# A change to a kernel

A Trainium2 kernel in Tile. Each change is traced through the code before it is run; then its result is given, and at the end why.

## The inputs

From the reference program:

~~~python
kernel_name = 'mk_xattn_ffn_d2_seqx_r8_1f17cd'
~~~

The reference program's inputs, by name, type and shape:

~~~text
x: float32 [8, 128, 512]
ctx_4096: float32 [8, 128, 512]
mask_1x1xSxS2_ff0: float32 [1, 1, 128, 128]
L0_xattn_Wq: float32 [512, 512]
L0_xattn_bq: float32 [512]
L0_xattn_Wk: float32 [512, 512]
L0_xattn_bk: float32 [512]
L0_ffn_W: float32 [512, 512]
L0_ffn_b: float32 [512]
L0_ffn_A: float32 [64, 512]
L0_ffn_B: float32 [512, 64]
L0_ffn_gate_w: float32 [4, 512]
L0_ffn_gate_b: float32 [4]
L1_xattn_q_proj_w: float32 [4096, 512]
L1_xattn_k_proj_w: float32 [1024, 512]
L1_xattn_v_proj_w: float32 [1024, 512]
L1_xattn_o_proj_w: float32 [512, 4096]
L1_xattn_q_norm_w: float32 [128]
L1_xattn_k_norm_w: float32 [128]
L1_ffn_gate_w: int32 [512, 1792]
L1_ffn_gate_z: int32 [4, 1792]
L1_ffn_gate_s: float32 [4, 1792]
L1_ffn_up_w: int32 [512, 1792]
L1_ffn_up_z: int32 [4, 1792]
L1_ffn_up_s: float32 [4, 1792]
L1_ffn_down_w: int32 [1792, 512]
L1_ffn_down_z: int32 [14, 512]
L1_ffn_down_s: float32 [14, 512]
~~~

## The kernel

This version passes the check below.

~~~python
import math
from contextlib import ExitStack, nullcontext
import concourse.bass as bass
import concourse.tile as tile
from concourse import mybir
from concourse.masks import make_identity
from concourse._compat import with_exitstack
F32 = mybir.dt.float32
F32R = mybir.dt.float32r
I32 = mybir.dt.int32
AF = mybir.ActivationFunctionType
ALU = mybir.AluOpType
AX = mybir.AxisListType
PSUM = bass.MemoryType.PSUM
P = 128
D = 512
KT = D // P
NB = 8
HB = 4
TOK = HB * P
NG = 8
NREP = 4
HD = 128
SQ = 32
NQ = P // SQ
IC = 1792
NI = IC // P
LN_EPS = 1e-5
RMS_EPS = 1e-5
def f32(ap):
    return ap.bitcast(F32)
@with_exitstack
def tile_layers(ctx: ExitStack, tc: tile.TileContext, t, out: bass.AP):
    nc = tc.nc
    def pool(stack, name, bufs, space=None):
        kw = {"space": space} if space is not None else {}
        return stack.enter_context(tc.tile_pool(name=name, bufs=bufs, reuse_waits="tile", **kw))
    const = pool(ctx, "const", 1)
    stage = pool(ctx, "stage", 3)
    small = pool(ctx, "small", 3)
    big = pool(ctx, "big", 2)
    dram = ctx.enter_context(tc.tile_pool(name="dram", bufs=1, space=bass.MemoryType.DRAM))
    ident = const.tile([P, P], F32, name="ident")
    make_identity(nc, ident)
    nhalf = const.tile([P, 16], F32, name="nhalf")
    nc.vector.memset(nhalf, -0.5)
    def split_pool(h, lo, src):
        nc.gpsimd.tensor_scalar(h, src, 1.0, 1.0, ALU.mult, ALU.mult)
        nc.gpsimd.tensor_tensor(lo, src, f32(h), ALU.subtract)
    def split_fast(h, lo, src):
        nc.scalar.copy(h, src)
        nc.vector.tensor_tensor(lo, src, f32(h), ALU.subtract)
    def load_split(dram_ap, h, lo, split, n=D):
        s = stage.tile([P, D], F32, name="wstage")
        nc.sync.dma_start(s[:, :n], dram_ap)
        split(h, lo, s[:, :n])
    def mm3(o, ah, al, bh, bl, start, stop):
        nc.tensor.matmul(o, ah, bl, start=start, stop=False)
        nc.tensor.matmul(o, ah, bh, start=False, stop=False)
        nc.tensor.matmul(o, al, bh, start=False, stop=stop)
    def layernorm_x(x):
        st = small.tile([P, 6], F32, name="bnst")
        nc.vector.bn_stats(st, x)
        mv = small.tile([P, 2], F32, name="mv")
        nc.vector.bn_aggr(mv, st)
        rstd = small.tile([P, 1], F32, name="rstd")
        nc.gpsimd.tensor_scalar(rstd, mv[:, 1:2], 1.0, LN_EPS, ALU.mult, ALU.add)
        nc.gpsimd.tensor_tensor(rstd, rstd, nhalf[:, 0:1], ALU.pow)
        xn = stage.tile([P, D], F32, name="xn", bufs=2)
        nc.vector.tensor_scalar(xn, x, mv[:, 0:1], rstd, ALU.subtract, ALU.mult)
        return xn
    def layernorm_t(xn, nh, nl, cols, ps_tr, extra=None, tag="tr"):
        tp = ps_tr.tile([P, KT, P], F32, name=tag)
        for k in range(KT):
            nc.tensor.transpose(tp[:, k, :], xn[:, k * P : (k + 1) * P], ident)
        nc.scalar.copy(nh[:, :, cols], tp)
        nc.vector.tensor_tensor(nl[:, :, cols], tp, f32(nh[:, :, cols]), ALU.subtract)
        if extra is not None:
            nc.scalar.copy(extra[:, :, cols], tp)
    def layernorm_T(hf, ps_tr, extra=None):
        nh = big.tile([P, KT, TOK], F32R, name="xnT_h")
        nl = big.tile([P, KT, TOK], F32R, name="xnT_l")
        for b in range(HB):
            layernorm_t(layernorm_x(xs[hf][:, b, :]), nh, nl, slice(b * P, (b + 1) * P), ps_tr, extra)
        return nh, nl
    xs = [const.tile([P, HB, D], F32, name=f"xs{hf}") for hf in range(2)]
    s0 = ctx.enter_context(ExitStack())
    cpool = pool(s0, "cpool", 1)
    kvp = pool(s0, "kvp", 2)
    w0 = pool(s0, "w0", 1)
    l0 = pool(s0, "l0", 1)
    cTh = [cpool.tile([P, KT, TOK], F32R, name=f"cT_h{hf}") for hf in range(2)]
    cTl = [cpool.tile([P, KT, TOK], F32R, name=f"cT_l{hf}") for hf in range(2)]
    def load_ctxT(hf, split):
        for k in range(KT):
            load_split(
                t["ctxT"][k * P : (k + 1) * P, hf * TOK : (hf + 1) * TOK],
                cTh[hf][:, k, :], cTl[hf][:, k, :], split,
            )
    ps_tr = pool(s0, "ps_tr", 2, PSUM)
    ps_s = pool(s0, "ps_s", 1, PSUM)
    ps_kv = pool(s0, "ps_kv", 3, PSUM)
    ps_mm = pool(s0, "ps_mm", 2, PSUM)
    wts = {}
    def tile_w0(nm):
        wts[nm] = tuple(
            w0.tile([P, KT, D], F32R, name=("wq0_" if nm == "WqT" else "wkf0_") + p) for p in "hl"
        )
    tile_w0("WqT")
    tile_w0("WkT")
    def load_w0(nm, split):
        h, lo = wts[nm]
        for k in range(KT):
            load_split(t[nm][k * P : (k + 1) * P, :], h[:, k, :], lo[:, k, :], split)
    bq_sb = w0.tile([P, KT], F32, name="bq_sb")
    bk_sb = w0.tile([P, KT], F32, name="bk_sb")
    b0 = w0.tile([P, D], F32, name="b0")
    gb = w0.tile([P, 4], F32, name="gb")
    ag = w0.tile([P, KT, P], F32, name="ag")
    bTh, bTl = (w0.tile([P, D], F32R, name=f"bT_{p}") for p in "hl")
    nc.vector.memset(ag[:, :, 68:128], 0.0)
    scale0 = 1.0 / math.sqrt(D)
    def proj_T(w, src, bias, dst):
        for j in range(KT):
            ps = ps_mm.tile([P, TOK], F32, name="mm")
            cols = slice(j * P, (j + 1) * P)
            for k in range(KT):
                mm3(
                    ps, w[0][:, k, cols], w[1][:, k, cols], src[0][:, k, :], src[1][:, k, :],
                    k == 0, k == KT - 1,
                )
            nc.scalar.activation(dst[:, j, :], ps, AF.Identity, bias=bias[:, j : j + 1])
    def layer0(hf):
        xt = xs[hf]
        xn = layernorm_T(hf, ps_tr)
        kT = l0.tile([P, KT, TOK], F32, name="k0T", bufs=2)
        proj_T(wts["WkT"], (cTh[hf], cTl[hf]), bk_sb, kT)
        yield
        qT = l0.tile([P, KT, TOK], F32, name="qx", bufs=2)
        proj_T(wts["WqT"], xn, bq_sb, qT)
        yield
        sp = ps_s.tile([P, HB, P], F32, name="s")
        for b in range(HB):
            cols = slice(b * P, (b + 1) * P)
            for j in range(KT):
                nc.tensor.matmul(
                    sp[:, b, :], qT[:, j, cols], kT[:, j, cols], start=(j == 0), stop=(j == KT - 1)
                )
        nm = small.tile([P, HB], F32, name="nm")
        nc.vector.tensor_reduce(nm, sp, AX.X, ALU.max, negate=True)
        nms = l0.tile([P, HB], F32, name="nms")
        nc.vector.tensor_scalar(nms, nm, scale0, None, ALU.mult)
        pr = l0.tile([P, HB, P], F32, name="p0")
        sm = small.tile([P, HB], F32, name="sm")
        for b in range(HB):
            nc.scalar.activation(
                pr[:, b, :], sp[:, b, :], AF.Exp, bias=nms[:, b : b + 1], scale=scale0,
                accum_out=sm[:, b : b + 1],
            )
        rs = small.tile([P, HB], F32, name="rs")
        nc.vector.reciprocal(rs, sm)
        yield
        tp = ps_tr.tile([P, HB, P], F32, name="tr")
        for b in range(HB):
            nc.tensor.transpose(tp[:, b, :], pr[:, b, :], ident)
        pTh = l0.tile([P, HB, P], F32R, name="p0T")
        pTl = l0.tile([P, HB, P], F32, name="p0").bitcast(F32R)
        nc.scalar.copy(pTh, tp)
        nc.vector.tensor_tensor(pTl, tp, f32(pTh), ALU.subtract)
        for b in range(HB):
            ch, cl = (l0.tile([P, D], F32R, name=f"cn_{p}", bufs=1) for p in "hl")
            load_split(t["ctx"][hf * HB + b], ch, cl, split_pool)
            ps = ps_mm.tile([P, D], F32, name="mm")
            mm3(ps, pTh[:, b, :], pTl[:, b, :], ch, cl, True, True)
            nc.vector.scalar_tensor_tensor(
                xt[:, b, :], ps, rs[:, b : b + 1], xt[:, b, :], ALU.mult, ALU.add
            )
        yield
        xf = l0.tile([P, KT, TOK], F32, name="qx", bufs=2)
        nh, nl = layernorm_T(hf, ps_tr, xf)
        for b in range(HB):
            nc.gpsimd.tensor_tensor(xt[:, b, :], xt[:, b, :], b0, ALU.add)
        yield
        agp = ps_s.tile([P, HB, P], F32, name="s")
        for b in range(HB):
            cols = slice(b * P, (b + 1) * P)
            for k in range(KT):
                nc.tensor.matmul(
                    agp[:, b, :], xf[:, k, cols], ag[:, k, :], start=(k == 0), stop=(k == KT - 1)
                )
        gs = l0.tile([P, HB, 4], F32, name="gs")
        nc.vector.tensor_tensor(
            gs, agp[:, :, 64:68], gb.unsqueeze(1).to_broadcast([P, HB, 4]), ALU.add
        )
        gm = l0.tile([P, HB], F32, name="gm")
        nc.vector.tensor_reduce(gm, gs, AX.X, ALU.max)
        ge = l0.tile([P, HB, 4], F32, name="ge")
        nc.vector.tensor_tensor(ge, gs, gm.unsqueeze(2).to_broadcast([P, HB, 4]), ALU.subtract)
        nc.scalar.activation(ge, ge, AF.Exp)
        gsum = l0.tile([P, HB], F32, name="gsum")
        nc.vector.tensor_reduce(gsum, ge, AX.X, ALU.add)
        nc.vector.reciprocal(gsum, gsum)
        nc.vector.tensor_tensor(ge, ge, gsum.unsqueeze(2).to_broadcast([P, HB, 4]), ALU.mult)
        top = l0.tile([P, HB], F32, name="top")
        nc.vector.tensor_reduce(top, ge, AX.X, ALU.max)
        rtop = l0.tile([P, HB], F32, name="rtop")
        nc.vector.reciprocal(rtop, top)
        fac = l0.tile([P, HB, 4], F32, name="fac")
        nc.vector.tensor_tensor(fac[:, :, 0], top, rtop, ALU.mult)
        hi = l0.tile([P, HB, 4], F32, name="ghi")
        lo_ = l0.tile([P, HB, 4], F32, name="glo")
        nc.vector.tensor_copy(hi[:, :, 3], gs[:, :, 3])
        nc.vector.tensor_tensor(hi[:, :, 2], gs[:, :, 2], gs[:, :, 3], ALU.max)
        nc.vector.tensor_tensor(hi[:, :, 1], gs[:, :, 1], hi[:, :, 2], ALU.max)
        nc.vector.tensor_copy(lo_[:, :, 1], gs[:, :, 0])
        nc.vector.tensor_tensor(lo_[:, :, 2], gs[:, :, 1], lo_[:, :, 1], ALU.max)
        nc.vector.tensor_tensor(lo_[:, :, 3], gs[:, :, 2], lo_[:, :, 2], ALU.max)
        nc.vector.tensor_tensor(fac[:, :, 1:4], hi[:, :, 1:4], lo_[:, :, 1:4], ALU.is_gt)
        nc.vector.tensor_tensor(
            fac[:, :, 1:4], fac[:, :, 1:4], fac[:, :, 0:1].to_broadcast([P, HB, 3]), ALU.mult
        )
        hm = l0.tile([P, HB, P], F32, name="p0")
        for j, (a, z) in enumerate(((0, 8), (8, 16), (16, 32), (32, 64))):
            nc.vector.tensor_tensor(
                hm[:, :, 64 + a : 64 + z], agp[:, :, a:z], fac[:, :, j : j + 1].to_broadcast([P, HB, z - a]),
                ALU.mult,
            )
        nc.scalar.copy(hm[:, :, 0:64].bitcast(F32R), hm[:, :, 64:128])
        nc.vector.tensor_tensor(
            hm[:, :, 64:128].bitcast(F32R), hm[:, :, 64:128], hm[:, :, 0:64], ALU.subtract
        )
        yield
        tp = ps_tr.tile([P, HB, P], F32, name="tr")
        for b in range(HB):
            nc.tensor.transpose(tp[:, b, :], hm[:, b, :], ident)
        hmT = l0.tile([P, HB, P], F32R, name="p0T")
        nc.scalar.copy(hmT, tp)
        wh, wl = wts["WT"]
        for b in range(HB):
            cols = slice(b * P, (b + 1) * P)
            ps = ps_mm.tile([P, D], F32, name="mm")
            for k in range(KT):
                mm3(ps, nh[:, k, cols], nl[:, k, cols], wh[:, k, :], wl[:, k, :], k == 0, False)
            nc.tensor.matmul(ps, hmT[:, b, :], bTl, start=False, stop=False)
            nc.tensor.matmul(ps, hmT[:, b, :], bTh, start=False, stop=True)
            nc.vector.tensor_tensor(xt[:, b, :], ps, xt[:, b, :], ALU.add)
    wk_st, cT_st = (l0.tile([P, KT, TOK], F32, name="qx", bufs=2) for _ in range(2))
    wq_st = l0.tile([P, KT, TOK], F32, name="k0T", bufs=2)
    for k in range(KT):
        rows = slice(k * P, (k + 1) * P)
        nc.sync.dma_start(cT_st[:, k, :], t["ctxT"][rows, 0:TOK])
        nc.sync.dma_start(wk_st[:, k, :], t["WkT"][rows, :])
    for b in range(HB):
        nc.sync.dma_start(xs[0][:, b, :], t["x"][b])
    nc.sync.dma_start(bk_sb, t["bk"])
    nc.sync.dma_start(bq_sb, t["bq"])
    for k in range(KT):
        nc.sync.dma_start(wq_st[:, k, :], t["WqT"][k * P : (k + 1) * P, :])
    h, lo = wts["WkT"]
    for k in range(KT):
        split_fast(cTh[0][:, k, :], cTl[0][:, k, :], cT_st[:, k, :])
        split_fast(h[:, k, :], lo[:, k, :], wk_st[:, k, :])
    h, lo = wts["WqT"]
    for k in range(KT):
        (split_pool if k > 1 else split_fast)(h[:, k, :], lo[:, k, :], wq_st[:, k, :])
    A, B = layer0(0), layer0(1)
    next(A)
    load_ctxT(1, split_pool)
    for b in range(HB):
        nc.sync.dma_start(xs[1][:, b, :], t["x"][HB + b])
    nc.sync.dma_start(b0, t["ffn_b"].to_broadcast([P, D]))
    nc.sync.dma_start(gb, t["gate_b"].to_broadcast([P, 4]))
    nc.sync.dma_start(ag[:, :, 0:64], t["AT"].rearrange("(k p) r -> p k r", p=P))
    nc.sync.dma_start(ag[:, :, 64:68], t["gwT"].rearrange("(k p) r -> p k r", p=P))
    bs = stage.tile([P, D], F32, name="wstage")
    nc.sync.dma_start(bs[0:64, :], t["BT"])
    nc.sync.dma_start(bs[64:128, :], t["BT"])
    split_pool(bTh, bTl, bs)
    next(B)
    next(A)
    tile_w0("WT")
    load_w0("WT", split_pool)
    next(B)
    done = False
    order = [A, B]
    while order:
        for it in list(order):
            try:
                next(it)
            except StopIteration:
                order.remove(it)
    def rms_factor(ssq, n, kind):
        ms = small.tile([P, 4], F32, name="ms" + kind)
        nc.gpsimd.tensor_scalar(ms[:, :n], ssq, 1.0 / HD, RMS_EPS, ALU.mult, ALU.add)
        r = small.tile([P, 4], F32, name="rr" + kind)
        nc.gpsimd.tensor_tensor(r[:, :n], ms[:, :n], nhalf[:, :n], ALU.pow)
        return r
    wqn = const.tile([P, HD], F32, name="wqn")
    wkn = const.tile([P, HD], F32, name="wkn")
    nc.sync.dma_start(wqn, t["qnw"].to_broadcast([P, HD]))
    nc.sync.dma_start(wkn, t["knw"].to_broadcast([P, HD]))
    nc.vector.scalar_tensor_tensor(wkn, wkn, 1.0 / math.sqrt(HD), wqn, ALU.mult, ALU.mult)
    kT_d, v_d = {}, {}
    for g in range(NG):
        for hf in range(2):
            kT_d[g, hf] = dram.tile([P, NQ, HB * SQ], F32, name=f"kT_d{g}_{hf}")
            v_d[g, hf] = dram.tile([2, P, HB * HD], F32, name=f"v_d{g}_{hf}")
    def kv_group(g):
        wst = kvp.tile([P, KT, 2 * HD], F32, name="wkv", bufs=1)
        nc.sync.dma_start(wst, t["kvT"][g].rearrange("(k p) n -> p k n", p=P))
        wh, wl = (kvp.tile([P, KT, 2 * HD], F32R, name=f"wkv_{p}") for p in "hl")
        for k in range(KT):
            split_fast(wh[:, k, :], wl[:, k, :], wst[:, k, :])
        for hf in range(2):
            kn = kvp.tile([P, HB, HD], F32, name="kn", bufs=1)
            vh = kvp.tile([P, HB, HD], F32R, name="vh")
            vl = kvp.tile([P, HB, HD], F32R, name="vl")
            for b0_ in (0, 2):
                ps = ps_kv.tile([P, 2, 2 * HD], F32, name="kv")
                for i in range(2):
                    cols = slice((b0_ + i) * P, (b0_ + i + 1) * P)
                    for k in range(KT):
                        mm3(
                            ps[:, i, :], cTh[hf][:, k, cols], cTl[hf][:, k, cols], wh[:, k, :], wl[:, k, :],
                            k == 0, k == KT - 1,
                        )
                ssq = small.tile([P, 2], F32, name="kssq")
                for i in range(2):
                    junk = small.tile([P, HD], F32, name="junk", bufs=2)
                    nc.scalar.activation(junk, ps[:, i, 0:HD], AF.Square, accum_out=ssq[:, i : i + 1])
                bs = slice(b0_, b0_ + 2)
                nc.scalar.copy(vh[:, bs, :], ps[:, :, HD:])
                nc.vector.tensor_tensor(vl[:, bs, :], ps[:, :, HD:], f32(vh[:, bs, :]), ALU.subtract)
                rk = rms_factor(ssq, 2, "k")
                for i in range(2):
                    nc.vector.scalar_tensor_tensor(
                        kn[:, b0_ + i, :], ps[:, i, 0:HD], rk[:, i : i + 1], wkn, ALU.mult, ALU.mult
                    )
            nc.sync.dma_start(v_d[g, hf][0], f32(vh).rearrange("p b d -> p (b d)"))
            nc.sync.dma_start(v_d[g, hf][1], f32(vl).rearrange("p b d -> p (b d)"))
            kb = kvp.tile([P, NQ, HB, SQ], F32, name="kT", bufs=1)
            nc.vector.transpose(
                kb.rearrange("p j b a -> p b j a"), kn.rearrange("p b (j c) -> p b j c", c=SQ)
            )
            nc.sync.dma_start(kT_d[g, hf], kb.rearrange("p j b a -> p j (b a)"))
    for g in range(NG):
        kv_group(g)
    s0.close()
    mask_sb = const.tile([P, P], F32, name="mask_sb")
    sg_sb = const.tile([P, NI, KT], F32, name="sg_sb")
    su_sb = const.tile([P, NI, KT], F32, name="su_sb")
    sd_sb = const.tile([P, KT, NI], F32, name="sd_sb")
    nc.sync.dma_start(mask_sb, t["mask"])
    nc.sync.dma_start(sg_sb, t["gsT"].rearrange("(c p) g -> p c g", p=P))
    nc.sync.dma_start(su_sb, t["usT"].rearrange("(c p) g -> p c g", p=P))
    nc.sync.dma_start(sd_sb, t["dsT"].rearrange("(c p) g -> p c g", p=P))
    NE = 3
    LAG = 3
    fth = pool(ctx, "fth", NE)
    l1s = ctx.enter_context(ExitStack())
    pwo = pool(l1s, "pwo", 6)
    pv = pool(l1s, "pv", 3)
    pat = pool(l1s, "pat", 2)
    pk = pool(l1s, "pk", 3)
    wk = pool(l1s, "wk", 2)
    pst = pool(l1s, "pst", 5)
    pwq = pool(l1s, "pwq", 7)
    pp = l1s.enter_context(ExitStack())
    ps_tr = pool(pp, "ps_tr1", 2, PSUM)
    ps_s = pool(pp, "ps_s1", 2, PSUM)
    ps_o = pool(pp, "ps_o", 2, PSUM)
    ps_q = pool(pp, "ps_q", 2, PSUM)
    blocks = [(g, hf) for g in range(NG - 2) for hf in range(2)]
    blocks += [(NG - 2, 0), (NG - 1, 0), (NG - 1, 1), (NG - 2, 1)]
    wsets, wset = [], []
    for j, (g, hf) in enumerate(blocks):
        if j == 0 or blocks[j - 1][0] != g:
            wsets.append((g, HB * j))
        wset.append(len(wsets) - 1)
    NU = NG * NB
    INT0 = 12
    FILL = {61:3,62:4,63:7,64:4,65:12}
    wq, wo, kTt, vht, vlt = ({} for _ in range(5))
    qs, rqs, qTs, prs, pTs, aTs = ({} for _ in range(6))
    staged = {}
    def load_dma(kind, v, k):
        g = wsets[v][0]
        w = staged[kind, v, k] = pst.tile([P, D], F32, name="wst")
        if kind == "q":
            src = t["qpT"][k * P : (k + 1) * P, g * D : (g + 1) * D]
        else:
            src = t["opT"][(g * NREP + k) * HD : (g * NREP + k + 1) * HD, :]
        nc.sync.dma_start(w, src)
    def load_cut(kind, v, k):
        h, lo = ((pwq if kind == "q" else pwo).tile([P, D], F32R, name=f"w{kind}_{p}") for p in "hl")
        (split_pool if v else split_fast)(h, lo, staged.pop((kind, v, k)))
        (wq if kind == "q" else wo)[v, k] = (h, lo)
    def kv_load(g, hf):
        queue = nc.scalar if (g, hf) == blocks[0] else nc.sync
        kTt[g, hf] = pk.tile([P, NQ, HB, SQ], F32, name="kT")
        for k in range(NQ):
            queue.dma_start(
                kTt[g, hf][k * SQ : (k + 1) * SQ].rearrange("p i b a -> p i (b a)"),
                kT_d[g, hf][:, k, :].rearrange("(i c) e -> c i e", c=SQ),
            )
        for i, (d, p) in enumerate(((vht, "h"), (vlt, "l"))):
            d[g, hf] = pv.tile([P, HB, HD], F32R, name=f"v{p}")
            queue.dma_start(f32(d[g, hf]).rearrange("p b d -> p (b d)"), v_d[g, hf][i])
    def q_stage(u):
        j, i = divmod(u, HB)
        v, cols = wset[j], slice(i * P, (i + 1) * P)
        nh, nl = xn1[blocks[j][1]]
        ps = ps_q.tile([P, D], F32, name="mm")
        for k in range(KT):
            mm3(ps, nh[:, k, cols], nl[:, k, cols], *wq[v, k], k == 0, k == KT - 1)
        q = wk.tile([P, D], F32, name="q")
        nc.scalar.copy(q, ps)
        ssq = small.tile([P, NREP], F32, name="qssq")
        for r in range(NREP):
            junk = wk.tile([P, HD], F32, name="junkq", bufs=2)
            nc.scalar.activation(
                junk, ps[:, r * HD : (r + 1) * HD], AF.Square, accum_out=ssq[:, r : r + 1]
            )
        qs[u] = q
        rqs[u] = rms_factor(ssq, NREP, "q")
    def qT_stage(u):
        tp = ps_tr.tile([P, NREP, P], F32, name="tr")
        for r in range(NREP):
            nc.tensor.transpose(tp[:, r, :], qs[u][:, r * HD : (r + 1) * HD], ident)
        qTs[u] = wk.tile([P, NREP, P], F32, name="qT", bufs=9)
        nc.scalar.copy(qTs[u], tp)
    last_s = [None]
    def s_stage(u):
        j, i = divmod(u, HB)
        sp = ps_s.tile([P, NREP, P], F32, name="s")
        for r in range(NREP):
            last_s[0] = nc.tensor.matmul(
                sp[:, r, :], qTs[u][:, r, :], kTt[blocks[j]][:, :, i, :], start=True, stop=True
            )
        for r in range(NREP):
            nc.vector.scalar_tensor_tensor(
                sp[:, r, :], sp[:, r, :], rqs[u][:, r : r + 1], mask_sb, ALU.mult, ALU.add
            )
        nm = small.tile([P, NREP], F32, name="nm")
        nc.vector.tensor_reduce(nm, sp, AX.X, ALU.max, negate=True)
        pr = pat.tile([P, NREP, P], F32, name="pr", bufs=3)
        sm = small.tile([P, NREP], F32, name="sm")
        for r in range(NREP):
            nc.scalar.activation(
                pr[:, r, :], sp[:, r, :], AF.Exp, bias=nm[:, r : r + 1], accum_out=sm[:, r : r + 1]
            )
        rs = small.tile([P, NREP], F32, name="rs")
        nc.vector.reciprocal(rs, sm)
        nc.gpsimd.tensor_tensor(pr, pr, rs.unsqueeze(2).to_broadcast([P, NREP, P]), ALU.mult)
        prs[u] = pr
    def pT_stage(u):
        tp = ps_tr.tile([P, NREP, P], F32, name="tr")
        for r in range(NREP):
            nc.tensor.transpose(tp[:, r, :], prs[u][:, r, :], ident)
        ph, pl = (pat.tile([P, NREP, P], F32R, name=f"pT_{p}") for p in "hl")
        nc.scalar.copy(ph, tp)
        nc.vector.tensor_tensor(pl, tp, f32(ph), ALU.subtract)
        pTs[u] = (ph, pl)
    def av_stage(u):
        j, i = divmod(u, HB)
        av = ps_o.tile([P, NREP, P], F32, name="o")
        mm3(av, vht[blocks[j]][:, i, :], vlt[blocks[j]][:, i, :], *pTs[u], True, True)
        ah, al = (pat.tile([P, NREP, P], F32R, name=f"aT_{p}") for p in "hl")
        nc.scalar.copy(ah, av)
        nc.vector.tensor_tensor(al, av, f32(ah), ALU.subtract)
        aTs[u] = (ah, al)
    def o_stage(u):
        j, i = divmod(u, HB)
        hf = blocks[j][1]
        ah, al = aTs[u]
        po = ps_o.tile([P, D], F32, name="o")
        for r in range(NREP):
            mm3(po, ah[:, r, :], al[:, r, :], *wo[wset[j], r], r == 0, r == NREP - 1)
        nc.vector.tensor_tensor(xs[hf][:, i, :], po, xs[hf][:, i, :], ALU.add)
    wint = {
        (m, c): dram.tile([P, D], F32, name=f"wint_{m}{c}") for m in ("gate", "up", "down") for c in range(NI)
    }
    def int_dma(m, c):
        wi, zi = (
            wk.tile([P, NREP, P], F32, name="qT", bufs=9).bitcast(I32).rearrange("p r c -> p (r c)")
            for _ in range(2)
        )
        staged[m, c] = (wi, zi)
        if m == "down":
            nc.sync.dma_start(wi, t["down_w"][c * P : (c + 1) * P, :])
            nc.sync.dma_start(zi, t["down_z"][c : c + 1, :].to_broadcast([P, D]))
        else:
            cols = slice(c * P, (c + 1) * P)
            nc.sync.dma_start(
                wi.rearrange("p (g c) -> p g c", c=P), t[m + "_w"][:, cols].rearrange("(g p) c -> p g c", p=P)
            )
            nc.sync.dma_start(
                zi.rearrange("p (g c) -> p g c", c=P), t[m + "_z"][:, cols].unsqueeze(0).to_broadcast([P, KT, P])
            )
    def int_sub(m, c):
        wi, zi = staged.pop((m, c))
        nc.vector.tensor_tensor(wi.bitcast(F32R), wi, zi, ALU.subtract)
        nc.sync.dma_start(wint[m, c], wi.bitcast(F32))
    early, et = {}, {}
    def spare(p):
        return pwq.tile([P, D], F32R, name=f"wq_{p}")
    def early_w(m, c):
        et[m, c] = spare("h" if m == "gate" else "l")
        nc.sync.dma_start(f32(et[m, c]), wint[m, c])
    def early_unit(m, g, c):
        if n >= NU - 1 and g % 2:
            ps = ps_s.tile([P, NREP, P], F32, name="s").rearrange("p r c -> p (r c)")
        else:
            ps = ps_q.tile([P, D], F32, name="mm")
        nh, nl = xn2[0]
        w = et[m, c][:, g * P : (g + 1) * P]
        nc.tensor.matmul(ps, w, nl[:, g, :], start=True, stop=False)
        nc.tensor.matmul(ps, w, nh[:, g, :], start=False, stop=True)
        s = (sg_sb if m == "gate" else su_sb)[:, c, g : g + 1]
        if g % 2 == 0:
            et[m, c, g] = wk.tile([P, NREP, P], F32, name="qT", bufs=9).rearrange("p r c -> p (r c)")
            nc.scalar.activation(et[m, c, g], ps, AF.Copy, scale=s)
        else:
            d = et[m, c, g - 1]
            if (m, g) in (("gate",3),("up",3)):
                a2 = wk.tile([P, NREP, P], F32, name="qT", bufs=9).rearrange("p r c -> p (r c)")
                nc.scalar.activation(a2, ps, AF.Copy, scale=s)
                nc.gpsimd.tensor_tensor(d, d, a2, ALU.add)
            else:
                nc.vector.scalar_tensor_tensor(d, ps, s, d, ALU.mult, ALU.add)
        if g == 3:
            nc.gpsimd.tensor_tensor(et[m, c, 0], et[m, c, 0], et[m, c, 2], ALU.add)
            if m == "gate":
                th = early[c] = fth.tile([P, TOK], F32, name="the")
                nc.scalar.activation(th, et[m, c, 0], AF.Tanh, scale=0.5)
                nc.vector.scalar_tensor_tensor(th, th, 1.0, et[m, c, 0], ALU.add, ALU.mult)
            else:
                th = early[c]
                nc.vector.scalar_tensor_tensor(th, th, 0.5, et[m, c, 0], ALU.mult, ALU.mult)
    tasks = {}
    def at(n, fn, *a):
        tasks.setdefault(n, []).append((fn, a))
    for v, (g, u0) in enumerate(wsets):
        for k in range(KT):
            at(u0 - 10 + k, load_dma, "q", v, k)
            at(u0 - 8 + k, load_cut, "q", v, k)
            at(u0 - 6 + k, load_dma, "o", v, k)
            at(u0 - 4 + k, load_cut, "o", v, k)
    for j, (g, hf) in enumerate(blocks):
        at(HB * j - 5, kv_load, g, hf)
    for i in range(3 * NI):
        m, c = ("gate", "up", "down")[i % 3], i // 3
        at(INT0 + i, int_dma, m, c)
        at(INT0 + 2 + i, int_sub, m, c)
    EW0 = min(FILL) - 2
    for c in range(NE):
        for m in ("gate", "up"):
            at(EW0 + c, early_w, m, c)
    fill = [(m, g, c) for c in range(NE) for m in ("gate", "up") for g in range(KT)]
    def filler(n, k):
        m = FILL.get(n, 0)
        for _ in range(m * (k + 1) // 6 - m * k // 6):
            if fill:
                early_unit(*fill.pop(0))
    xn2, xnb = {}, {}
    norms = {}
    for b in range(NB):
        norms[NU - (3 if b < HB else 1) * HB + b % HB] = b
    xn1 = [layernorm_T(hf, ps_tr) for hf in range(2)]
    for n in range(-10, NU + 3):
        for k, (fn, off) in enumerate((
            (qT_stage, 2), (s_stage, 1), (pT_stage, 0), (q_stage, 3), (av_stage, 0), (o_stage, -1)
        )):
            if 0 <= n + off < NU:
                hold = fn is q_stage and -1 <= n < 1
                with tc.issue_after(last_s[0].ins) if hold else nullcontext():
                    fn(n + off)
            filler(n, k)
        for fn, a in tasks.get(n, []):
            fn(*a)
        for b in [b for u, b in norms.items() if u == n - (4 if b < HB else 2)]:
            hf, i = divmod(b, HB)
            if i == 0:
                xn2[hf] = tuple(big.tile([P, KT, TOK], F32R, name=f"xnT_{p}") for p in "hl")
            layernorm_t(xnb[b], *xn2[hf], slice(i * P, (i + 1) * P), ps_q, tag="mm")
        b = norms.get(n - 1)
        if b is not None:
            xnb[b] = layernorm_x(xs[b // HB][:, b % HB, :])
    l1s.close()
    fh = pool(ctx, "fh", LAG)
    fa = pool(ctx, "fa", 1)
    fp = pool(ctx, "fp", 2)
    fw = pool(ctx, "fw", 3)
    ps_f = pool(ctx, "ps_f", 4, PSUM)
    acc = fa.tile([P, KT, 2, TOK], F32, name="acc")
    def weights(m, c):
        wf = fw.tile([P, D], F32R, name=f"wf_{m}")
        nc.sync.dma_start(f32(wf), wint[m, c])
        return wf
    def unit(eng, wf, g, rhs, s, dst, first, hs=(0, 1)):
        ps = ps_f.tile([P, 2, TOK], F32, name="f")
        w = wf[:, g * P : (g + 1) * P]
        for hf in hs:
            rh, rl = rhs(hf)
            nc.tensor.matmul(ps[:, hf, :], w, rl, start=True, stop=False)
            nc.tensor.matmul(ps[:, hf, :], w, rh, start=False, stop=True)
        sl = slice(hs[0], hs[-1] + 1)
        ps, dst = ps[:, sl, :], dst[:, sl, :]
        if first:
            nc.scalar.activation(dst, ps, AF.Copy, scale=s)
        elif eng == "A":
            a2 = fa.tile([P, 2, TOK], F32, name="tmp", bufs=2)[:, sl, :]
            nc.scalar.activation(a2, ps, AF.Copy, scale=s)
            nc.gpsimd.tensor_tensor(dst, dst, a2, ALU.add)
        else:
            nc.vector.scalar_tensor_tensor(dst, ps, s, dst, ALU.mult, ALU.add)
    def late(c):
        return nc.vector if c == ORDER[-1] else nc.gpsimd
    hts, wfs, gu, ths = {}, {}, {}, {}
    def up_unit(m, g, c):
        s_sb = sg_sb if m == "gate" else su_sb
        if g == 0:
            wfs[m] = weights(m, c)
        if g % 2 == 0:
            gu[m, g] = fp.tile([P, 2, TOK], F32, name=f"{m}{g}", bufs=2)
        unit(
            "V", wfs[m], g, lambda hf: (xn2[hf][0][:, g, :], xn2[hf][1][:, g, :]),
            s_sb[:, c, g : g + 1], gu[m, g - g % 2], g % 2 == 0, (1,) if c < NE else (0, 1),
        )
    def part(ap, c):
        return ap[:, 1:, :] if c < NE else ap
    def merge(m, c):
        a, b = (part(gu[m, g], c) for g in (0, 2))
        late(c).tensor_tensor(a, a, b, ALU.add)
    def silu(c):
        ga = part(gu["gate", 0], c)
        ths[c] = fh.tile([P, 2, TOK], F32, name="th", bufs=3)
        th = part(ths[c], c)
        nc.scalar.activation(th, ga, AF.Silu)
    def gated(c):
        th = ths.pop(c)
        tp = part(th, c)
        nc.vector.tensor_tensor(tp, tp, part(gu["up", 0], c), ALU.mult)
        hh, hl = (fh.tile([P, 2, TOK], F32R, name=f"h_{p}") for p in "hl")
        if c < NE and c != ORDER[-1]:
            nc.scalar.copy(hh[:, 0, :], early[c])
        nc.scalar.copy(part(hh, c), tp)
        hts[c] = (th, hh, hl)
    def rest(c):
        th, hh, hl = hts[c]
        if c < NE and c != ORDER[-1]:
            late(c).tensor_tensor(hl[:, 0, :], early[c], f32(hh[:, 0, :]), ALU.subtract)
        late(c).tensor_tensor(part(hl, c), part(th, c), part(f32(hh), c), ALU.subtract)
    def on_act(c):
        i = ORDER.index(c)
        return (1,3) if i==11 else (3,)
    def down_unit(o, c, hs=None, eng=None):
        if o == 0 and hs != (1,):
            wfs["down", c] = weights("down", c)
        hh, hl = first_h if hs == (0,) else hts[c][1:]
        if eng is None:
            eng = "A" if o in on_act(c) else "V"
        unit(
            eng, wfs["down", c], o, lambda hf: (hh[:, hf, :], hl[:, hf, :]),
            sd_sb[:, o, c : c + 1], acc[:, o], c == ORDER[0], hs or (0, 1),
        )
    first_h = []
    def first_half():
        c = ORDER[-1]
        first_h.extend(fh.tile([P, 1, TOK], F32R, name=f"h1_{p}", bufs=1) for p in "hl")
        nc.scalar.copy(first_h[0][:, 0, :], early[c])
        nc.gpsimd.tensor_tensor(first_h[1][:, 0, :], early[c], f32(first_h[0][:, 0, :]), ALU.subtract)
    ORDER = [3,0,4,1,5]+list(range(6,14))+[2]
    for i in range(NI - NE):
        O_ = [NE + i] + list(range(NE))[i * NE // (NI - NE) : (i + 1) * NE // (NI - NE)]
    DOWN = {i: (i - LAG,) for i in range(LAG, NI + LAG)}
    def emit(seq, i):
        c = ORDER[i] if i < NI else NI
        for it in seq.split():
            k, j = it[0], it[1:]
            if k in "gu" and c < NI:
                m = "gate" if k == "g" else "up"
                merge(m, c) if j == "m" else up_unit(m, int(j), c)
            elif k == "a":
                down_unit(int(j), ORDER[-1], (0,), AE[int(j)])
            elif k == "d":
                for p in DOWN.get(i, ()):
                    down_unit(int(j), ORDER[p])
            elif k in "SHL" and c < NI:
                {"S": silu, "H": gated, "L": rest}[k](c)
    AE, BE = "VAVA", "VAVA"
    for i in range(NI - 1):
        if i == NI - 3:
            first_half()
        emit("g0 d0 g2 g1 u0 g3 gm d1 u2 u1 d3 d2 u3 um S H L", i)
    with tc.manual_schedule(engines={mybir.EngineType.DVE}):
        emit("g0 d0 a0 g2 g1 a1 u0 g3 gm a2 u2 u1 S a3 u3 um H d1 L d3 d2", NI - 1)
        for i in range(NI, NI + LAG - 1):
            emit("d0 d1 d2 d3", i)
        for o in range(KT):
            down_unit(o, ORDER[-1], (1,), BE[o])
        for hf in range(2):
            xt = xs[hf]
            for b in range(0, HB, 2):
                tp = ps_f.tile([P, 2, TOK], F32, name="f")
                for i in range(2):
                    cols = slice((b + i) * P, (b + i + 1) * P)
                    for o in range(KT):
                        nc.tensor.transpose(tp[:, i, o * P : (o + 1) * P], acc[:, o, hf, cols], ident)
                for i in range(2):
                    nc.vector.tensor_tensor(xt[:, b + i, :], tp[:, i, :], xt[:, b + i, :], ALU.add)
                    nc.sync.dma_start(out[hf * HB + b + i], xt[:, b + i, :])
def kernel(**inputs):
    import numpy as np
    import concourse.bacc as bacc
    from concourse.bass_utils import run_bass_kernel_spmd
    g = {k: np.asarray(v) for k, v in inputs.items()}
    kp = g["L1_xattn_k_proj_w"].T.reshape(D, NG, HD)
    vp = g["L1_xattn_v_proj_w"].T.reshape(D, NG, HD)
    lay = {
        "x": g["x"],
        "ctx": g["ctx_4096"],
        "ctxT": g["ctx_4096"].reshape(NB * P, D).T,
        "mask": g["mask_1x1xSxS2_ff0"].reshape(P, P),
        "WqT": g["L0_xattn_Wq"].T,
        "WkT": g["L0_xattn_Wk"].T,
        "bq": g["L0_xattn_bq"].reshape(KT, P).T,
        "bk": g["L0_xattn_bk"].reshape(KT, P).T,
        "WT": g["L0_ffn_W"].T,
        "ffn_b": g["L0_ffn_b"].reshape(1, D),
        "AT": g["L0_ffn_A"].T,
        "BT": g["L0_ffn_B"].T,
        "gwT": g["L0_ffn_gate_w"].T,
        "gate_b": g["L0_ffn_gate_b"].reshape(1, 4),
        "qpT": g["L1_xattn_q_proj_w"].T,
        "kvT": np.concatenate([kp, vp], axis=2).transpose(1, 0, 2),
        "opT": g["L1_xattn_o_proj_w"].T,
        "qnw": g["L1_xattn_q_norm_w"].reshape(1, HD),
        "knw": g["L1_xattn_k_norm_w"].reshape(1, HD),
        "gate_w": g["L1_ffn_gate_w"],
        "gate_z": g["L1_ffn_gate_z"],
        "gsT": g["L1_ffn_gate_s"].T,
        "up_w": g["L1_ffn_up_w"],
        "up_z": g["L1_ffn_up_z"],
        "usT": g["L1_ffn_up_s"].T,
        "down_w": g["L1_ffn_down_w"],
        "down_z": g["L1_ffn_down_z"],
        "dsT": g["L1_ffn_down_s"].T,
    }
    lay = {k: np.ascontiguousarray(v) for k, v in lay.items()}
    nc = bacc.Bacc("TRN2", target_bir_lowering=False, num_devices=1)
    aps, arrays = {}, {}
    for k, a in lay.items():
        arrays[f"in_{k}"] = a
        aps[k] = nc.dram_tensor(f"in_{k}", a.shape, mybir.dt.from_np(a.dtype), kind="ExternalInput").ap()
    o = nc.dram_tensor("out_0", (NB, P, D), F32, kind="ExternalOutput").ap()
    with tile.TileContext(nc, schedule_with_timeline_sim=True) as tc:
        tile_layers(tc, aps, o)
    r = run_bass_kernel_spmd(nc, [arrays], core_ids=[0])
    return r.results[0]["out_0"]
~~~

## The check

Each version is built for the chip and then run in the instruction-level simulator with its race detector on. The run must end, and the outputs must be finite and agree with the reference within bounds. A version can fail by a data race, a semaphore race, a deadlock, NaN or inf, wrong values, a read of memory that it has not written, or a refusal by the build. The simulator fills memory that was never written with NaN and refuses most reads of bytes that still belong to an earlier tile. Tile gives a tile its slot at its first write; tiles of one tag take their slots in the order in which the code first writes them, while other ready work may be reordered; a deadlock over slots is found when the kernel is built.

## Change 1, to the kernel above

~~~diff
--- before.py
+++ after.py
@@ -345,12 +345,12 @@
             nc.sync.dma_start(kT_d[g, hf], kb.rearrange("p j b a -> p j (b a)"))
     for g in range(NG):
         kv_group(g)
+        if g == NG - 3:
+            xn1 = [layernorm_T(hf, ps_tr) for hf in range(2)]
     s0.close()
-    mask_sb = const.tile([P, P], F32, name="mask_sb")
     sg_sb = const.tile([P, NI, KT], F32, name="sg_sb")
     su_sb = const.tile([P, NI, KT], F32, name="su_sb")
     sd_sb = const.tile([P, KT, NI], F32, name="sd_sb")
-    nc.sync.dma_start(mask_sb, t["mask"])
     nc.sync.dma_start(sg_sb, t["gsT"].rearrange("(c p) g -> p c g", p=P))
     nc.sync.dma_start(su_sb, t["usT"].rearrange("(c p) g -> p c g", p=P))
     nc.sync.dma_start(sd_sb, t["dsT"].rearrange("(c p) g -> p c g", p=P))
@@ -365,6 +365,9 @@
     wk = pool(l1s, "wk", 2)
     pst = pool(l1s, "pst", 5)
     pwq = pool(l1s, "pwq", 7)
+    mask_sb = wk.tile([P, NQ, P], F32, name="mask_sb", bufs=1)
+    for r in range(NREP):
+        nc.sync.dma_start(mask_sb[r * SQ : (r + 1) * SQ], t["mask"].rearrange("(i a) c -> a i c", a=SQ))
     pp = l1s.enter_context(ExitStack())
     ps_tr = pool(pp, "ps_tr1", 2, PSUM)
     ps_s = pool(pp, "ps_s1", 2, PSUM)
@@ -379,9 +382,9 @@
         wset.append(len(wsets) - 1)
     NU = NG * NB
     INT0 = 12
-    FILL = {61:3,62:4,63:7,64:4,65:12}
+    FILL = {60: 3, 61: 4, 62: 7, 63: 4, 64: 12}
     wq, wo, kTt, vht, vlt = ({} for _ in range(5))
-    qs, rqs, qTs, prs, pTs, aTs = ({} for _ in range(6))
+    qps, qss, rqs, qbs, q_d, qTs, sps, nms, sms, prs, tps, pTs, avs, aTs, pos = ({} for _ in range(15))
     staged = {}
     def load_dma(kind, v, k):
         g = wsets[v][0]
@@ -406,83 +409,104 @@
         for i, (d, p) in enumerate(((vht, "h"), (vlt, "l"))):
             d[g, hf] = pv.tile([P, HB, HD], F32R, name=f"v{p}")
             queue.dma_start(f32(d[g, hf]).rearrange("p b d -> p (b d)"), v_d[g, hf][i])
-    def q_stage(u):
+    def q_mm(u, ks):
         j, i = divmod(u, HB)
         v, cols = wset[j], slice(i * P, (i + 1) * P)
         nh, nl = xn1[blocks[j][1]]
-        ps = ps_q.tile([P, D], F32, name="mm")
-        for k in range(KT):
-            mm3(ps, nh[:, k, cols], nl[:, k, cols], *wq[v, k], k == 0, k == KT - 1)
-        q = wk.tile([P, D], F32, name="q")
-        nc.scalar.copy(q, ps)
-        ssq = small.tile([P, NREP], F32, name="qssq")
+        if ks[0] == 0:
+            qps[u] = ps_q.tile([P, D], F32, name="mm")
+        for k in ks:
+            mm3(qps[u], nh[:, k, cols], nl[:, k, cols], *wq[v, k], k == 0, k == KT - 1)
+    def q_ssq(u):
+        ssq = qss[u] = small.tile([P, NREP], F32, name="qssq")
         for r in range(NREP):
             junk = wk.tile([P, HD], F32, name="junkq", bufs=2)
             nc.scalar.activation(
-                junk, ps[:, r * HD : (r + 1) * HD], AF.Square, accum_out=ssq[:, r : r + 1]
-            )
-        qs[u] = q
-        rqs[u] = rms_factor(ssq, NREP, "q")
-    def qT_stage(u):
-        tp = ps_tr.tile([P, NREP, P], F32, name="tr")
-        for r in range(NREP):
-            nc.tensor.transpose(tp[:, r, :], qs[u][:, r * HD : (r + 1) * HD], ident)
-        qTs[u] = wk.tile([P, NREP, P], F32, name="qT", bufs=9)
-        nc.scalar.copy(qTs[u], tp)
-    last_s = [None]
-    def s_stage(u):
+                junk, qps[u][:, r * HD : (r + 1) * HD], AF.Square, accum_out=ssq[:, r : r + 1]
+            )
+    def q_rms(u):
+        rqs[u] = rms_factor(qss.pop(u), NREP, "q")
+    def q_turn(u):
+        q = wk.tile([P, NREP, HD], F32, name="q", bufs=1)
+        nc.vector.tensor_tensor(
+            q, qps.pop(u).rearrange("p (r d) -> p r d", d=HD),
+            rqs.pop(u).unsqueeze(2).to_broadcast([P, NREP, HD]), ALU.mult,
+        )
+        qb = qbs[u] = wk.tile([P, NQ, NREP, SQ], F32, name="qb")
+        nc.vector.transpose(
+            qb.rearrange("p j r a -> p r j a"), q.rearrange("p r (j c) -> p r j c", c=SQ)
+        )
+    def q_write(u):
+        q_d[u] = dram.tile([P, NQ, NREP * SQ], F32, name=f"q_d{u}")
+        nc.sync.dma_start(q_d[u], qbs.pop(u).rearrange("p j r a -> p j (r a)"))
+    def q_read(u):
+        qTs[u] = wk.tile([P, NQ, NREP * SQ], F32, name="qT", bufs=10)
+        for j in range(NQ):
+            nc.sync.dma_start(
+                qTs[u][j * SQ : (j + 1) * SQ], q_d[u][:, j, :].rearrange("(i c) e -> c i e", c=SQ)
+            )
+    def s_mm(u):
         j, i = divmod(u, HB)
-        sp = ps_s.tile([P, NREP, P], F32, name="s")
-        for r in range(NREP):
-            last_s[0] = nc.tensor.matmul(
+        sp = sps[u] = ps_s.tile([P, NQ, P], F32, name="s")
+        for r in range(NQ):
+            nc.tensor.matmul(
                 sp[:, r, :], qTs[u][:, r, :], kTt[blocks[j]][:, :, i, :], start=True, stop=True
             )
-        for r in range(NREP):
-            nc.vector.scalar_tensor_tensor(
-                sp[:, r, :], sp[:, r, :], rqs[u][:, r : r + 1], mask_sb, ALU.mult, ALU.add
-            )
-        nm = small.tile([P, NREP], F32, name="nm")
-        nc.vector.tensor_reduce(nm, sp, AX.X, ALU.max, negate=True)
-        pr = pat.tile([P, NREP, P], F32, name="pr", bufs=3)
-        sm = small.tile([P, NREP], F32, name="sm")
-        for r in range(NREP):
+    def s_max(u):
+        sp = sps[u]
+        nc.vector.tensor_tensor(sp, sp, mask_sb, ALU.add)
+        nms[u] = small.tile([P, NQ], F32, name="nm")
+        nc.vector.tensor_reduce(nms[u], sp, AX.X, ALU.max, negate=True)
+    def s_exp(u):
+        pr = prs[u] = pat.tile([P, NQ, P], F32, name="pr", bufs=3)
+        sm = sms[u] = small.tile([P, NQ], F32, name="sm")
+        for r in range(NQ):
             nc.scalar.activation(
-                pr[:, r, :], sp[:, r, :], AF.Exp, bias=nm[:, r : r + 1], accum_out=sm[:, r : r + 1]
-            )
-        rs = small.tile([P, NREP], F32, name="rs")
-        nc.vector.reciprocal(rs, sm)
-        nc.gpsimd.tensor_tensor(pr, pr, rs.unsqueeze(2).to_broadcast([P, NREP, P]), ALU.mult)
-        prs[u] = pr
-    def pT_stage(u):
-        tp = ps_tr.tile([P, NREP, P], F32, name="tr")
-        for r in range(NREP):
+                pr[:, r, :], sps[u][:, r, :], AF.Exp, bias=nms[u][:, r : r + 1], accum_out=sm[:, r : r + 1]
+            )
+    def s_norm(u):
+        rs = small.tile([P, NQ], F32, name="rs")
+        nc.vector.reciprocal(rs, sms[u])
+        pr = prs[u]
+        nc.gpsimd.tensor_tensor(pr, pr, rs.unsqueeze(2).to_broadcast([P, NQ, P]), ALU.mult)
+    def p_mm(u):
+        tp = tps[u] = ps_tr.tile([P, NQ, P], F32, name="tr")
+        for r in range(NQ):
             nc.tensor.transpose(tp[:, r, :], prs[u][:, r, :], ident)
-        ph, pl = (pat.tile([P, NREP, P], F32R, name=f"pT_{p}") for p in "hl")
-        nc.scalar.copy(ph, tp)
-        nc.vector.tensor_tensor(pl, tp, f32(ph), ALU.subtract)
-        pTs[u] = (ph, pl)
-    def av_stage(u):
+    def p_cut(u):
+        ph, pl = pTs[u] = tuple(pat.tile([P, NQ, P], F32R, name=f"pT_{p}") for p in "hl")
+        nc.scalar.copy(ph, tps[u])
+        nc.vector.tensor_tensor(pl, tps[u], f32(ph), ALU.subtract)
+    def av_mm(u):
         j, i = divmod(u, HB)
-        av = ps_o.tile([P, NREP, P], F32, name="o")
-        mm3(av, vht[blocks[j]][:, i, :], vlt[blocks[j]][:, i, :], *pTs[u], True, True)
-        ah, al = (pat.tile([P, NREP, P], F32R, name=f"aT_{p}") for p in "hl")
-        nc.scalar.copy(ah, av)
-        nc.vector.tensor_tensor(al, av, f32(ah), ALU.subtract)
-        aTs[u] = (ah, al)
-    def o_stage(u):
+        av = avs[u] = ps_o.tile([P, NQ, P], F32, name="o")
+        vh, vl = vht[blocks[j]][:, i, :], vlt[blocks[j]][:, i, :]
+        ph, pl = pTs[u]
+        nc.tensor.matmul(av, vl, ph, start=True, stop=False)
+        nc.tensor.matmul(av, vh, ph, start=False, stop=False)
+        nc.tensor.matmul(av, vh, pl, start=False, stop=True)
+    def av_cut(u):
+        ah, al = aTs[u] = tuple(pat.tile([P, NREP, P], F32R, name=f"aT_{p}") for p in "hl")
+        src = avs[u].rearrange("p i (r a) -> p r i a", a=SQ)
+        hp, lp = (x.rearrange("p r (i a) -> p r i a", a=SQ) for x in (ah, al))
+        nc.scalar.copy(hp, src)
+        nc.vector.tensor_tensor(lp, src, f32(hp), ALU.subtract)
+    def o_mm(u):
         j, i = divmod(u, HB)
-        hf = blocks[j][1]
         ah, al = aTs[u]
-        po = ps_o.tile([P, D], F32, name="o")
+        po = pos[u] = ps_o.tile([P, D], F32, name="o")
         for r in range(NREP):
             mm3(po, ah[:, r, :], al[:, r, :], *wo[wset[j], r], r == 0, r == NREP - 1)
-        nc.vector.tensor_tensor(xs[hf][:, i, :], po, xs[hf][:, i, :], ALU.add)
+    def o_add(u):
+        j, i = divmod(u, HB)
+        x = xs[blocks[j][1]][:, i, :]
+        nc.vector.tensor_tensor(x, pos[u], x, ALU.add)
     wint = {
         (m, c): dram.tile([P, D], F32, name=f"wint_{m}{c}") for m in ("gate", "up", "down") for c in range(NI)
     }
     def int_dma(m, c):
         wi, zi = (
-            wk.tile([P, NREP, P], F32, name="qT", bufs=9).bitcast(I32).rearrange("p r c -> p (r c)")
+            wk.tile([P, NREP, P], F32, name="qT", bufs=10).bitcast(I32).rearrange("p r c -> p (r c)")
             for _ in range(2)
         )
         staged[m, c] = (wi, zi)
@@ -508,7 +532,7 @@
         et[m, c] = spare("h" if m == "gate" else "l")
         nc.sync.dma_start(f32(et[m, c]), wint[m, c])
     def early_unit(m, g, c):
-        if n >= NU - 1 and g % 2:
+        if len(fill) < 8 and g % 2:
             ps = ps_s.tile([P, NREP, P], F32, name="s").rearrange("p r c -> p (r c)")
         else:
             ps = ps_q.tile([P, D], F32, name="mm")
@@ -518,12 +542,12 @@
         nc.tensor.matmul(ps, w, nh[:, g, :], start=False, stop=True)
         s = (sg_sb if m == "gate" else su_sb)[:, c, g : g + 1]
         if g % 2 == 0:
-            et[m, c, g] = wk.tile([P, NREP, P], F32, name="qT", bufs=9).rearrange("p r c -> p (r c)")
+            et[m, c, g] = wk.tile([P, NREP, P], F32, name="qT", bufs=10).rearrange("p r c -> p (r c)")
             nc.scalar.activation(et[m, c, g], ps, AF.Copy, scale=s)
         else:
             d = et[m, c, g - 1]
             if (m, g) in (("gate",3),("up",3)):
-                a2 = wk.tile([P, NREP, P], F32, name="qT", bufs=9).rearrange("p r c -> p (r c)")
+                a2 = wk.tile([P, NREP, P], F32, name="qT", bufs=10).rearrange("p r c -> p (r c)")
                 nc.scalar.activation(a2, ps, AF.Copy, scale=s)
                 nc.gpsimd.tensor_tensor(d, d, a2, ALU.add)
             else:
@@ -538,24 +562,24 @@
                 th = early[c]
                 nc.vector.scalar_tensor_tensor(th, th, 0.5, et[m, c, 0], ALU.mult, ALU.mult)
     tasks = {}
-    def at(n, fn, *a):
-        tasks.setdefault(n, []).append((fn, a))
+    def at(n, kind, fn, *a):
+        tasks.setdefault((n, kind), []).append((fn, a))
     for v, (g, u0) in enumerate(wsets):
         for k in range(KT):
-            at(u0 - 10 + k, load_dma, "q", v, k)
-            at(u0 - 8 + k, load_cut, "q", v, k)
-            at(u0 - 6 + k, load_dma, "o", v, k)
-            at(u0 - 4 + k, load_cut, "o", v, k)
+            at(u0 - 10 + k, "load", load_dma, "q", v, k)
+            at(u0 - 8 + k, "cut", load_cut, "q", v, k)
+            at(u0 - 6 + k, "load", load_dma, "o", v, k)
+            at(u0 - 4 + k, "cut", load_cut, "o", v, k)
     for j, (g, hf) in enumerate(blocks):
-        at(HB * j - 5, kv_load, g, hf)
+        at(HB * j - 5, "load", kv_load, g, hf)
     for i in range(3 * NI):
         m, c = ("gate", "up", "down")[i % 3], i // 3
-        at(INT0 + i, int_dma, m, c)
-        at(INT0 + 2 + i, int_sub, m, c)
+        at(INT0 + i, "int", int_dma, m, c)
+        at(INT0 + 2 + i, "sub", int_sub, m, c)
     EW0 = min(FILL) - 2
     for c in range(NE):
         for m in ("gate", "up"):
-            at(EW0 + c, early_w, m, c)
+            at(EW0 + c, "load", early_w, m, c)
     fill = [(m, g, c) for c in range(NE) for m in ("gate", "up") for g in range(KT)]
     def filler(n, k):
         m = FILL.get(n, 0)
@@ -566,26 +590,38 @@
     norms = {}
     for b in range(NB):
         norms[NU - (3 if b < HB else 1) * HB + b % HB] = b
-    xn1 = [layernorm_T(hf, ps_tr) for hf in range(2)]
-    for n in range(-10, NU + 3):
-        for k, (fn, off) in enumerate((
-            (qT_stage, 2), (s_stage, 1), (pT_stage, 0), (q_stage, 3), (av_stage, 0), (o_stage, -1)
-        )):
-            if 0 <= n + off < NU:
-                hold = fn is q_stage and -1 <= n < 1
-                with tc.issue_after(last_s[0].ins) if hold else nullcontext():
-                    fn(n + off)
-            filler(n, k)
-        for fn, a in tasks.get(n, []):
-            fn(*a)
-        for b in [b for u, b in norms.items() if u == n - (4 if b < HB else 2)]:
+    ROUND = [
+        (1, s_mm), (3, q_rms), (0, p_cut), (4, q_mm, (0,)), (1, s_max), (0, av_mm), "int", (2, q_read),
+        (0, av_cut), (3, q_turn), (4, q_mm, (1, 2, 3)), (1, s_exp), "load", (3, q_write), "cut", "sub",
+        (0, o_mm), (1, s_norm), (4, q_ssq), (1, p_mm), (0, o_add),
+    ]
+    def round_(n):
+        k = 0
+        for it in ROUND:
+            if isinstance(it, str):
+                for fn, a in tasks.get((n, it), []):
+                    fn(*a)
+            elif 0 <= n + it[0] < NU:
+                it[1](n + it[0], *it[2:])
+            if not isinstance(it, str) and it[1] in (s_mm, s_max, av_mm, s_exp, o_mm, p_mm):
+                filler(n, k)
+                k += 1
+        for b in [b for u, b in norms.items() if u == n - (3 if b < HB else 1)]:
             hf, i = divmod(b, HB)
             if i == 0:
                 xn2[hf] = tuple(big.tile([P, KT, TOK], F32R, name=f"xnT_{p}") for p in "hl")
             layernorm_t(xnb[b], *xn2[hf], slice(i * P, (i + 1) * P), ps_q, tag="mm")
-        b = norms.get(n - 1)
+        b = norms.get(n)
         if b is not None:
             xnb[b] = layernorm_x(xs[b // HB][:, b % HB, :])
+    FIRST, LAST = 1, 51
+    for n in range(-10, FIRST):
+        round_(n)
+    with tc.manual_schedule():
+        for n in range(FIRST, LAST):
+            round_(n)
+    for n in range(LAST, NU + 2):
+        round_(n)
     l1s.close()
     fh = pool(ctx, "fh", LAG)
     fa = pool(ctx, "fa", 1)
~~~

### Trace

1. Hunks in order.
   - `xn1` is built inside the `kv_group` loop at g == 5, with tag "tr" of the s0 pools.
   - `mask_sb` moves to `wk` as [128,4,128], filled by four DMAs.
   - `FILL` starts at 60.
   - The q path becomes `q_mm`, `q_ssq`, `q_rms`, `q_turn`, `q_write` and `q_read`, with tags "q" (1 slot), "qb" (2), "qT" (10) and DRAM tiles `q_d`.
   - Score, softmax, av and o stages are cut into pieces. The last axes of `qT`, `pT` and `av` now run as (query block, rep × 32).
   - `early_unit` picks its bank by `len(fill)`.
   - Tasks gain kinds, and `ROUND` fixes an order.
   - Rounds 1..50 run under `tc.manual_schedule()`. The last round is 65.

2. Is the new layout right? `q_turn` block-transposes, so qb[32i+c, j, r, a] = q[32i+a, r, 32j+c]. `q_read` puts `q_d[32i+c, j, e]` at qT[32j+c, i, e]. Partition is then head dim 32j+c and the column is (r,a) of query block i. `s_mm` yields rows (r,a), slot i, keys in natural order. `mask_sb[r*32+a, i, c]` holds mask[32i+a, c]. These match, and `av_cut` maps `p i (r a)` back to `p r (i a)`. Values agree.

3. Are scales kept? `q_turn` multiplies by `rqs`, `wkn` still carries 1/sqrt(HD), and `s_max` only adds the mask. The row maximum is then taken on scaled scores. Closed.

4. Are operands legal? `av_cut` on Vector has one PSUM input and three free dims. `s_max` reads one PSUM and one SBUF tensor. gpsimd sees only `pr`, `rs` and small tiles in SBUF. The Trainium skill's PSUM page bars GpSimd from PSUM and allows a VectorE instruction one PSUM tensor input; both hold.

5. Space in `wk` and const: mask +2048−512, qb +4096, q −2048, qT +2048, net +5632 bytes. The phase sums in KiB to: const 18.2, stage 10, small about 2, big 32, fth 6, pwo 24, pv 12, pat 22, pk 6, wk 29, pst 10, pwq 28. That is about 199, below 208.

6. PSUM slots in program order. "mm" has 2 slots: `q_mm(n+4,(0,))` opens a tile while `qps[n+3]` lives, which is two. Tile n+2 was read in the previous round. "s" is opened and drained in one round. "tr" is opened by `p_mm(n+1)` after `p_cut(n)`. "o" holds av and po of one unit. All fit.

7. "qT" with 10: at round n, the pairs of n−2 and n−1 are live (4), plus a new pair (2) and `qT(n+2)` (1), which is 7. It fits. Fillers pop 3, 4, 7, 4 and then 6 of 24, and `k` advances 0..5 even when a stage is out of range. Closed.

8. `pwq` has 7 slots. For v=1 (u0=8), cuts fall in rounds 0..3. In round 3 the eighth live tile would be v1 k3, but `q_mm(7,(1,2,3))` stands before "cut" in `ROUND`, so v0's tiles have been read by then. It fits.

9. `pst` has 5 slots. "load" now precedes "cut". At round 44, o loads of v6 (0,1,2) and q loads of v7 (0,1,2) make 6. The sync DMA waits for `load_cut` of v6 o0 on Pool. Does Pool need that stalled queue first? Pool's earlier work in round 44 is `q_rms(47)`, fed by rounds up to 43, and the cut's source was loaded earlier. By itself this is a stall, not a cycle.

10. `pwo` has 6 slots for each of "wo_h" and "wo_l". For v=0, four tiles are read by `o_mm(0)`..`o_mm(7)` since `wset` is 0 for units 0..7; `o_mm(u)` runs in round u. For v=1, `at(u0 - 4 + k, "cut", load_cut, "o", v, k)` gives rounds 4, 5, 6, 7. Live counts at those cuts are 5, 6, then 7 in round 6. So `load_cut("o",1,2)` needs a v0 slot whose last reader is `o_mm(7)` in round 7.

11. Can that cut wait? Being v=1 it uses `split_pool`, so its first write is `nc.gpsimd.tensor_scalar(h, ...)` on Pool. Later in the same round comes `(1, s_norm)`: `s_norm(7)` runs `nc.gpsimd.tensor_tensor(pr, pr, rs...)`, also on Pool. Under `tc.manual_schedule()` with no engine set named (the tail names only DVE), rounds 1..50 keep code order on Pool, so `s_norm(7)` stands behind the cut.

12. What does `o_mm(7)` need? It reads `aTs[7]` from `av_cut(7)`, which reads `av_mm(7)`, which reads `pTs[7]` from `p_cut(7)`. That reads `tps[7]` from `p_mm(7)`, which transposes `prs[7]` after `s_norm(7)`. The chain is cut o2 → slot → `o_mm(7)` → `av_mm(7)` → `p_mm(7)` → `s_norm(7)` → cut o2. It closes.

13. Did the unchanged cut times hold in the base? There `o_stage` had offset −1, so the slot came even later. However, nothing pinned Pool's order there, so the normalisation of `pr` could be scheduled ahead of the waiting cut. The order fixed here removes that freedom. The same shape recurs at v=2 (round 14) and onward.

14. Remaining places: `xn1` at g == 5 follows all of layer 0, and its "big" slots are free. `xn2[0]` opens in round 55 after `q_mm(55)` in round 51. `layernorm_x` stands after `o_add(n)` in its round. `q_d` write to read goes through one tracked DRAM tile. No race appears.

15. Forecast: layout, banks and space hold. The Pool cycle of steps 10–12 exists on every schedule that obeys the manual order, and would be met when slots are assigned in the build. The residual doubt is whether the bare `manual_schedule()` covers Pool. A deadlock is expected.

Verdict before the run: it deadlocks (chance of passing: 12 in 100).

### Result

The version deadlocked.

~~~text
DeadlockException: Deadlock detected!
Tile wo_h_3667 (needed by I-3669, InstTensorScalarPtr from kernel.py::48) is waiting for a slot of tag 'wo_h' (without tag= or offset=, a tile's tag is its name) of pool 'pwo' (bufs=6); all of that tag's slots are held by wo_h_2886, wo_h_2924, wo_h_2967, wo_h_3033, wo_h_3485, wo_h_3576.
If the tiles on a line above must be live at the same time, raise bufs= for their tag or give some of them another tag.
  line 793, in kernel: with tile.TileContext(nc, schedule_with_timeline_sim=True) as tc:
~~~

## Trying a fix

Steps 10–12 found it: `wo_h_3667` is v=1's third tile, held out by v0's four and v1's first two. Tiles k2 and k3 must be cut after `o_mm(u0 - 1)`, yet before `o_mm(u0)`. Step 9's sixth `pst` tile similarly precedes its release.

~~~diff
--- before.py
+++ after.py
@@ -570,5 +570,5 @@
             at(u0 - 8 + k, "cut", load_cut, "q", v, k)
             at(u0 - 6 + k, "load", load_dma, "o", v, k)
-            at(u0 - 4 + k, "cut", load_cut, "o", v, k)
+            at(u0 - (4, 3, 0, 0)[k], "cut", load_cut, "o", v, k)
     for j, (g, hf) in enumerate(blocks):
         at(HB * j - 5, "load", kv_load, g, hf)
@@ -593,5 +593,5 @@
     ROUND = [
         (1, s_mm), (3, q_rms), (0, p_cut), (4, q_mm, (0,)), (1, s_max), (0, av_mm), "int", (2, q_read),
-        (0, av_cut), (3, q_turn), (4, q_mm, (1, 2, 3)), (1, s_exp), "load", (3, q_write), "cut", "sub",
+        (0, av_cut), (3, q_turn), (4, q_mm, (1, 2, 3)), (1, s_exp), "cut", "load", (3, q_write), "sub",
         (0, o_mm), (1, s_norm), (4, q_ssq), (1, p_mm), (0, o_add),
     ]
~~~

At round u0 the cuts of k2 and k3 follow the last read of the old set and precede `o_mm(u0)`, so six `pwo` slots suffice, also for v6 to v8. Two staged o tiles live longer, but with "cut" before "load" `pst` peaks at four of five. `pwq` cuts still follow `q_mm`. No space is added. The remaining risk is a later fault in space, slots or values that the deadlock hid. Chance of passing: 77 in 100.

The patched version passed the check.

The run confirms the patched version on the check; it was not run on a chip. The patch cures the deadlock with `pwo` still at six. It gives up lead time: k2 and k3 are now cut in round u0, shortly before `o_mm(u0)` reads them. "must be cut after `o_mm(u0 - 1)`" holds only for six slots, and as a time of execution. In the code, by steps 11 and 12, it is enough for this cycle that the cut stands behind `s_norm(u0 - 1)` on Pool; such a place was not run. The swap of "cut" and "load" was not tested alone, so its need is not proven.

## Why change 1 failed

Where engines keep code order, a tile's first write that has to wait for a slot must not stand on its engine ahead of work there that the release of that slot needs. Here the order comes from `with tc.manual_schedule():` and from `ROUND`, which puts "cut" before `(1, s_norm)`. The original passing kernel also had six slots and cut k2 before the last reader. There the tasks of a round ran after its stages, so the normalisation in `s_stage(7)` already stood ahead of that cut in the code, and these rounds were not under `manual_schedule()`.

On a chip. The build stops while the instructions are being ordered, so no program exists and nothing reaches a chip.

The trace in hindsight. The forecast of a deadlock was right, and steps 10 to 12 gave its true cause.

Step 4 is false in "gpsimd sees only `pr`, `rs` and small tiles". Pool also runs `split_pool` on [P, D] weight tiles and the `early_unit` additions on [P, 512] tiles. All of them are in SBUF, so the legality result stands.

Step 13 explains the base by its free order alone. It misses that the change also moved the cut: in the base the normalisation for unit 7 came before the cut of k2 in the code.

Step 15's doubt whether the bare `manual_schedule()` covers Pool is answered as likely yes, since the reported wait matches the cycle. Step 9's stall on "wst" is not the reported fault. The patched version keeps `pst` at 5 but also puts "cut" before "load", so its pass does not show whether that stall alone would have been harmless.

To carry over. When a change pins the issue order of an engine that also makes the first write to rotating tiles, count the live tiles at each such write. If all slots are taken and the last reader of the one that must be freed depends, through data or through the fixed order of another engine, on work placed later on that same engine, the build deadlocks.
